# A change to a kernel

A Trainium2 kernel in raw Bass for eight cores. Each change is traced through the code before it is run; then its result is given, and at the end why.

## The inputs

From the reference program:

~~~python
kernel_name = 'mk_conv_seq_d1_conv_nchw192_8aa788'
_drawn_inputs = setup_inputs
def setup_inputs(seed: int = 0):
    np.random.seed(seed)
    _w = jnp.asarray
    def _rec_inputs():
        import jax
        import jax.numpy as jnp
        _gk = jax.random.key(seed)
        x = -0.0001538 + 1 * jax.random.normal(jax.random.fold_in(_gk, 1), (8, 192, 64, 64), jnp.float32)
        return x
    x = _rec_inputs()
    def _L0_conv_setup():
        import jax, jax.numpy as jnp
        import numpy as np
        LATENT = 96
        RDK = LATENT ** 0.5
        key = jax.random.key(seed)
        k1, k2, k3, k4, k5 = jax.random.split(key, 5)
        B, C, H, W = (8, 192, 64, 64)
        x = jax.random.normal(k1, (B, C, H, W), dtype=jnp.float32)
        Wt = jax.random.normal(k2, (3 * LATENT, C), dtype=jnp.float32) * 0.05
        bt = jax.random.normal(k3, (3 * LATENT,), dtype=jnp.float32) * 0.05
        Wd = jax.random.normal(k4, (C, LATENT), dtype=jnp.float32) * 0.05
        bd = jax.random.normal(k5, (C,), dtype=jnp.float32) * 0.05
        return {'x': x, 'Wt': Wt, 'bt': bt, 'Wd': Wd, 'bd': bd}
    _L0_conv_all = _L0_conv_setup()
    _L0_conv_in = {k: v for k, v in _L0_conv_all.items() if k in ('Wt', 'bt', 'Wd', 'bd', )}
    del _L0_conv_all
    return {
        "x": x,
        "L0_conv_Wt": _L0_conv_in["Wt"],
        "L0_conv_bt": _L0_conv_in["bt"],
        "L0_conv_Wd": _L0_conv_in["Wd"],
        "L0_conv_bd": _L0_conv_in["bd"],
    }
def setup_inputs(seed=0):
    import zlib
    import numpy as np
    out = dict(_drawn_inputs(seed))
    spreads = {}
    factors = {'L0_conv_Wt': 4.226}
    for name, (base, spread) in spreads.items():
        noise = np.random.default_rng([zlib.crc32(name.encode()), seed]).standard_normal(out[name].shape)
        drawn = base * np.exp(spread * noise) if base else spread * noise
        out[name] = jnp.asarray(drawn.astype(out[name].dtype))
    for name, factor in factors.items():
        out[name] = (out[name] * factor).astype(out[name].dtype)
    return out
~~~

## The kernel

This version passes the check below. Parts that the changes do not touch are left out, as marked.

~~~python
from contextlib import ExitStack
import numpy as np
import concourse.bass as bass
import concourse.mybir as mybir
from concourse.bass_utils import run_bass_kernel_spmd
F32 = mybir.dt.float32
F32R = mybir.dt.float32r
F16 = mybir.dt.float16
I32 = mybir.dt.int32
ALU = mybir.AluOpType
ACT = mybir.ActivationFunctionType
AX = mybir.AxisListType
P = 128
CHUNK = 512
def attention_conv_kernel(nc, x, x_parts, w_parts, wd, identity, out):
    C, N = x.shape
    L = wd.shape[0] - 1
    W3 = 3 * L
    R = C - P
    BIAS_LO = R + 32
    RB = BIAS_LO + 1
    HALVES = 2
    CH = C // HALVES
    CHUNKS = N // CHUNK
    QT = N // P
    KT = CHUNK // P
    MAXES = KT * CHUNKS
    V2 = 2 * L + 1
    ACC_STRIDE = CHUNK // 2
    HALF = CHUNK // 2
    END_ORDER = (1, 0)
    SCALE = float(L) ** -0.5
    P_SCALE_LOG = 10
    P_SHIFT = P_SCALE_LOG * float(np.log(2.0))
    QK_TOP_LOG = 11
    V_TOP_LOG = 14
    ROW_LOG = 15
    LS = L + 2
    LEAST = 2.0 ** -40
    EXPONENT_BITS = 0x7F800000
    KINDS = "qvk"
    S_RING = 3
    M_RING = 2
    P_RING = 5
    LAG = 2
    FIRST_QB = 2
    PASSES = [(0, 0, KT * FIRST_QB), (0, KT * FIRST_QB, QT)] + [(c, 0, QT) for c in range(1, CHUNKS)]
    LAST_PASS = len(PASSES) - 1
    BASE = [sum(end - first for _, first, end in PASSES[:p]) for p in range(len(PASSES) + 1)]
    TILES = BASE[-1]
    MAX_BASE = [b for b in BASE]
    PASS_OF = [p for p, (_, first, end) in enumerate(PASSES) for _ in range(first, end)]
    QK = [(name[0], int(name[1:])) for name in "k0 q0 q1 q2 q3 q4 q5 q6 q7 k1 k2 k3 k4 k5 k6 k7".split()]
    FROM_PSUM = 3
    TILE_BANK = {"k0": "s0", "q0": "s1", "q1": "s2", "q2": "a0", "q3": "a1", "q4": "a0", "q5": "a1", "q6": "a0",
                 "q7": "a1"}
    Y_USES = [(name[0], int(name[1:])) for name in "v0 v1 k1 k2 k3 k4 v2 v3 f0 v4 v5 v6 v7 k5 k6 k7".split()]
    Y_AT = {(0, 0): ("k", 2), (0, 2): ("k", 3), (0, 4): ("k", 4), (0, 6): ("v", 2),
            (1, 1): ("v", 3), (1, 5): ("v", 4), (1, 9): ("v", 5), (1, 13): ("v", 6), (1, 17): ("v", 7),
            (1, 21): ("k", 5), (2, 5): ("k", 6), (2, 10): ("k", 7)}
    WD_AT = (1, 19)
    FACTOR_AT = (1, 3)
    EARLY_MAXES = 4
    MAX_AT = []
    for p in range(LAST_PASS):
        pairs = (BASE[p + 1] - BASE[p]) // 2
        first, end = (0, pairs - 1) if p == 0 else (1, pairs - 2)
        start = EARLY_MAXES if p == 0 else 0
        due = BASE[p + 2] - BASE[p + 1] - start
        MAX_AT.append({2 * (first + i): range(start + i * due // (end - first), start + (i + 1) * due // (end - first))
                       for i in range(end - first)})
    JOIN_AT = [2 * (BASE[1] - BASE[0]) // 2 - 1] + [BASE[p + 1] - BASE[p] - 4 for p in range(1, LAST_PASS)]
    def maxima_at(p, r):
        due = MAX_AT[p].get(r - r % 2, ()) if p < LAST_PASS else ()
        return due[r % 2:r % 2 + 1], due[2:] if r % 2 else ()
    TURN_AT = [QT - 8] * LAST_PASS + [6]
    PROJECT_AT = [[QT - 5, QT - 1]] * LAST_PASS + [[10, 13]]
    y_view = out.rearrange("(h c) n -> c h n", h=HALVES)
    x_view = x.rearrange("(h c) n -> c h n", h=HALVES)
    ctx = ExitStack()
    with ctx:
        def sb(name, shape, dt=F32):
            return ctx.enter_context(nc.sbuf_tensor(name, shape, dt))
        def bank(name):
            return ctx.enter_context(nc.psum_tensor(name, [P, CHUNK], F32))
        def sem(name):
            return ctx.enter_context(nc.semaphore(name))
        x_stage = sb("x_stage", [P, CHUNKS, 2, CHUNK])
        x_hi = sb("x_hi", [P, CHUNKS, 2, CHUNK], F32R)
        x_lo = sb("x_lo", [P, CHUNKS, 2, CHUNK], F32R)
        w_in = sb("w_in", [P, 3, W3])
        wd_in = sb("wd_in", [L + 1, C])
        wa_hi = sb("wa_hi", [P, W3], F32R)
        wa_lo = sb("wa_lo", [P, W3], F32R)
        wb_mix = sb("wb_mix", [P, W3], F32R)
        wb_bias = sb("wb_bias", [RB, W3], F32R)
        wd_hi = sb("wd_hi", [L + 1, C], F32R)
        wd_lo = sb("wd_lo", [L + 1, C], F32R)
        ident = sb("ident", [P, P])
# ... lines 100 to 106 left out
        stat_diag = sb("stat_diag", [P, 7])
        stat_all = sb("stat_all", [P, 7])
        bound = sb("bound", [P, 3])
        inverse_bound = sb("inverse_bound", [P, 3])
        to_half = sb("to_half", [P, 3])
        v_power = sb("v_power", [P, 1])
        s_scale = sb("s_scale", [P, 1])
        q_hi = sb("q_hi", [LS, N], F16)
        q_lo = sb("q_lo", [L, N], F16)
        k_hi = sb("k_hi", [LS, N + CHUNK], F16)
        k_lo = sb("k_lo", [L, N], F16)
        v_all = sb("v_all", [L, N])
        v_ops = sb("v_ops", [P, QT, V2 + 1], F16)
        v_copied = sb("v_copied", [P, KT, L])
        copied = sb("copied", [L, 3, CHUNK])
        part_max = sb("part_max", [P, KT, CHUNKS])
        neg_max = sb("neg_max", [P, KT])
        max_rows = sb("max_rows", [P, 2, KT], F16)
        minus_row = sb("minus_row", [LS, 1], F16)
        first_factor = sb("first_factor", [P, KT])
        acc_first = sb("acc_first", [P, KT, V2])
        p_hi = sb("p_hi", [P, P_RING, CHUNK], F16)
        p_lo = sb("p_lo", [P, P_RING, CHUNK], F16)
        acc_sb = sb("acc_sb", [P, KT, V2])
        inverse = sb("inverse", [P, KT])
        att = sb("att", [P, KT, L + 1])
        att_hi = sb("att_hi", [L + 1, CHUNK], F32R)
        att_lo = sb("att_lo", [L + 1, CHUNK], F32R)
        y_sb = sb("y_sb", [CH, HALVES, CHUNK])
        wa_in, wb_in, bias_in = (w_in[:, i, :] for i in range(3))
        s_bank = [bank(f"s_bank{i}") for i in range(S_RING)]
        acc_bank = [bank(f"acc_bank{i}") for i in range(2)]
        y_bank = bank("y_bank")
        m_bank = [bank(f"m_bank{i}") for i in range(M_RING)]
        by_name = {"s0": s_bank[0], "s1": s_bank[1], "s2": s_bank[2], "a0": acc_bank[0], "a1": acc_bank[1]}
        end_s_bank = m_bank
        end_turn_bank = [y_bank, m_bank[0]]
        end_y_bank = [s_bank[0:2], [s_bank[2], m_bank[1]]]
        wa_landed = sem("wa_landed")
        wb_landed = sem("wb_landed")
        bias_landed = sem("bias_landed")
        wd_landed = sem("wd_landed")
        ident_in = sem("ident_in")
        bias_rows = sem("bias_rows")
        x_ones_set = sem("x_ones_set")
        columns_set = sem("columns_set")
        w_hi_done = sem("w_hi_done")
# ... lines 154 to 168 left out
        tile_lo_done = sem("tile_lo_done")
        tile_copied = sem("tile_copied")
        copy_lo_done = sem("copy_lo_done")
        v_turned = sem("v_turned")
        v_hi_done = sem("v_hi_done")
        v_copy_done = sem("v_copy_done")
        v_lo_done = sem("v_lo_done")
        wd_scaled = sem("wd_scaled")
        wd_hi_done = sem("wd_hi_done")
        wd_done = sem("wd_done")
        max_made = sem("max_made")
        max_taken = sem("max_taken")
        max_joined = sem("max_joined")
        max_rows_done = sem("max_rows_done")
        max_row_in = sem("max_row_in")
        keys_again = sem("keys_again")
        factor_made = sem("factor_made")
        factor_done = sem("factor_done")
        first_joined = sem("first_joined")
        first_added = sem("first_added")
        s_made = sem("s_made")
        p_done = sem("p_done")
        p_lo_done = sem("p_lo_done")
        pv_done = sem("pv_done")
        acc_out = [sem("acc_out0"), sem("acc_out1")]
        inverse_done = sem("inverse_done")
        acc_joined = sem("acc_joined")
        att_done = sem("att_done")
        att_turned = sem("att_turned")
        att_hi_done = sem("att_hi_done")
        att_lo_done = sem("att_lo_done")
        y_made = sem("y_made")
        x_res_in = sem("x_res_in")
        y_done = sem("y_done")
        y_out = sem("y_out")
        end_s_made = sem("end_s_made")
        end_p_done = sem("end_p_done")
        end_p_lo_done = sem("end_p_lo_done")
        end_pv_done = sem("end_pv_done")
        end_inverse_done = sem("end_inverse_done")
        end_scaled = sem("end_scaled")
        end_scaled_2 = sem("end_scaled_2")
        end_joined = sem("end_joined")
        end_turned = sem("end_turned")
        end_hi_done = sem("end_hi_done")
        end_lo_done = sem("end_lo_done")
        end_made = sem("end_made")
        end_done = sem("end_done")
        HALVES_KNOWN = 7
        S_SCALE_KNOWN = 8
        V_POWER_KNOWN = 9
        def half_cols(a):
            return slice(a * HALF, (a + 1) * HALF)
        def end_sums(s, c0, c1):
            return acc_bank[s // 2][:, (s % 2) * ACC_STRIDE + c0:(s % 2) * ACC_STRIDE + c1]
        def cols(j):
            return slice(j * CHUNK, (j + 1) * CHUNK)
        def pass_cols(p):
            return cols(p)
        def max_cols(p):
            return cols(0 if p <= 1 else p)
        def tile_bank(kind, i):
            name = f"{kind}{i}"
            return by_name[TILE_BANK[name]] if name in TILE_BANK else y_bank
        def wait_qk(eng, kind, i):
            u = QK.index((kind, i))
            if u < FROM_PSUM:
                eng.wait_ge(tile_lo_done, u + 1)
            else:
                eng.wait_ge(copy_lo_done, u - FROM_PSUM + 1)
        def wait_y_free(eng, kind, i):
            at = Y_USES.index((kind, i))
            if at == 0:
                eng.wait_ge(scale_step, 3)
            elif Y_USES[at - 1][0] == "v":
                eng.wait_ge(v_copy_done, Y_USES[at - 1][1] + 1)
            elif Y_USES[at - 1][0] == "f":
                eng.wait_ge(factor_done, 1)
            else:
                eng.wait_ge(tile_copied, QK.index(Y_USES[at - 1]) - FROM_PSUM + 1)
        block = ctx.enter_context(nc.Block())
        @block.sync
        def _(sp):
            def load_x(j):
                for part in range(2):
                    sp.dma_start(x_stage[:, j, part, :], x_parts[:, part, cols(j)]).then_inc(x_in[part][j], 16)
            def move_max_rows(p):
                sp.wait_ge(max_rows_done, 2 * p + 2)
                for r in range(2):
                    row = k_hi[L + r:L + r + 1, pass_cols(p)].rearrange("o (p t) -> o p t", t=KT)
                    sp.dma_start(row, max_rows[:, r, :]).then_inc(max_row_in, 16)
            def load_x_res(c):
                if c >= 1:
                    sp.wait_ge(y_out, 16 * HALVES * c)
                sp.dma_start(y_sb[:, :, :], x_view[:, :, cols(c)]).then_inc(x_res_in, 16)
            def store_y(c):
                for h in range(HALVES):
                    sp.wait_ge(y_done, HALVES * c + h + 1)
                    sp.dma_start(y_view[:, h, cols(c)], y_sb[:, h, :]).then_inc(y_out, 16)
# ... lines 268 to 284 left out
            for n, a in enumerate(END_ORDER):
                for h in range(HALVES):
                    sp.wait_ge(end_done, HALVES * n + h + 1)
                    at = slice((CHUNKS - 1) * CHUNK + a * HALF, (CHUNKS - 1) * CHUNK + (a + 1) * HALF)
                    sp.dma_start(y_view[:, h, at], y_sb[:, h, half_cols(a)]).then_inc(y_out, 16)
            sp.wait_ge(y_out, 16 * HALVES * (CHUNKS + 1))
        @block.gpsimd
        def _(pool):
            nc.gpsimd.memset(ones[:, :], 1.0).then_inc(columns_set, 1)
            nc.gpsimd.memset(stats[:, :], 0.0).then_inc(columns_set, 1)
            pool.wait_ge(columns_set, 2)
            nc.gpsimd.memset(x_lo[R:RB, :, 1, :].bitcast(F32), 1.0).then_inc(x_ones_set, 1)
            for j in range(CHUNKS):
                pool.wait_ge(x_hi_done, 2 * j + 1)
                if j == 0:
                    pool.wait_ge(x_ones_set, 1)
                nc.gpsimd.tensor_tensor(x_lo[:, j, 0, :], x_stage[:, j, 0, :], x_hi[:, j, 0, :], ALU.subtract)\
                    .then_inc(xa_lo_done, 1)
            pool.wait_ge(xa_lo_done, CHUNKS)
            nc.gpsimd.memset(v_ops[:, :, L:L + 1], 1.0).then_inc(columns_set, 1)
            pool.wait_ge(columns_set, 3)
            nc.gpsimd.memset(q_hi[L:LS, :], 2.0 ** ROW_LOG).then_inc(columns_set, 1)
            pool.wait_ge(columns_set, 4)
            nc.gpsimd.memset(minus_row[L:LS, :], -2.0 ** ROW_LOG).then_inc(columns_set, 1)
            pool.wait_ge(columns_set, 5)
            def copy_lo(u):
                kind, i = QK[u]
                n = u - FROM_PSUM
                hi, lo = (q_hi, q_lo) if kind == "q" else (k_hi, k_lo)
                at = max_cols(i + 1) if kind == "k" else cols(i)
                pool.wait_ge(tile_copied, n + 1)
                nc.gpsimd.tensor_tensor(lo[:, cols(i)], copied[:, n % 3, :], hi[0:L, at], ALU.subtract)\
                    .then_inc(copy_lo_done, 1)
            def copied_v_lo(i):
                tiles = slice(i * KT, (i + 1) * KT)
                pool.wait_ge(v_copy_done, i + 1)
                nc.gpsimd.tensor_tensor(v_ops[:, tiles, L + 1:V2], v_copied[:, :, :], v_ops[:, tiles, 0:L],
                                        ALU.subtract).then_inc(v_lo_done, 1)
            copied_v_lo(0)
            for u in range(FROM_PSUM, QK.index(("q", 6))):
                copy_lo(u)
            copied_v_lo(1)
            for u in range(QK.index(("q", 6)), QK.index(("k", 1))):
                copy_lo(u)
            for kind, i in Y_USES[2:Y_USES.index(("v", 7))]:
                if kind == "f":
                    continue
                if kind == "v":
                    copied_v_lo(i)
                else:
                    copy_lo(QK.index((kind, i)))
                if (kind, i) == ("v", 2):
                    for half in range(2):
                        pool.wait_ge(acc_out[half], 1)
                    nc.gpsimd.tensor_tensor(acc_first[:, :, 0:L], acc_first[:, :, 0:L], acc_first[:, :, L + 1:V2],
                                            ALU.add).then_inc(first_joined, 1)
                    pool.wait_ge(wd_landed, 16)
                    pool.wait_ge(scale_step, V_POWER_KNOWN)
                    nc.gpsimd.tensor_tensor(wd_in[0:L, :], wd_in[0:L, :], v_power[0:L, :].broadcast_to([L, C]),
                                            ALU.mult).then_inc(wd_scaled, 1)
                if (kind, i) == ("v", 5):
                    pool.wait_ge(first_joined, 1)
                    pool.wait_ge(factor_done, 1)
                    nc.gpsimd.tensor_tensor(acc_first[:, :, 0:L + 1], acc_first[:, :, 0:L + 1],
                                            first_factor[:, :].unsqueeze(2).broadcast_to([P, KT, L + 1]), ALU.mult)\
                        .then_inc(first_joined, 1)
            copied_v_lo(CHUNKS - 1)
            pool.wait_ge(wd_scaled, 1)
            pool.wait_ge(wd_hi_done, 1)
            nc.gpsimd.tensor_tensor(wd_lo[:, :], wd_in[:, :], wd_hi[:, :], ALU.subtract).then_inc(wd_done, 1)
            copy_lo(QK.index(("k", 5)))
            for c in range(CHUNKS - 1):
                if c == 1:
                    copy_lo(QK.index(("k", 6)))
                    copy_lo(QK.index(("k", 7)))
                for half in range(2):
                    pool.wait_ge(acc_out[half], c + 2)
                nc.gpsimd.tensor_tensor(acc_sb[:, :, 0:L], acc_sb[:, :, 0:L], acc_sb[:, :, L + 1:V2], ALU.add)\
                    .then_inc(acc_joined, 1)
                pool.wait_ge(acc_joined, c + 1)
                if c == 0:
                    pool.wait_ge(first_joined, 2)
                    nc.gpsimd.tensor_tensor(acc_sb[:, :, 0:L + 1], acc_sb[:, :, 0:L + 1], acc_first[:, :, 0:L + 1],
                                            ALU.add).then_inc(first_added, 1)
                    pool.wait_ge(first_added, 1)
                pool.wait_ge(inverse_done, c + 1)
                if c >= 1:
                    pool.wait_ge(att_turned, c)
                nc.gpsimd.tensor_tensor(att[:, :, :], acc_sb[:, :, 0:L + 1],
                                        inverse[:, :].unsqueeze(2).broadcast_to([P, KT, L + 1]), ALU.mult)\
                    .then_inc(att_done, 1)
        @block.tensor
        def _(pe):
            def max_product(p, n):
                number = MAX_BASE[p] + n
                kt, qb = n % KT, PASSES[p][1] // KT + n // KT
                if p <= 1 and kt == 0:
                    pe.wait_ge(tile_hi_done, QK.index(("q", qb)) + 1)
                if p >= 2 and n == 0:
                    pe.wait_ge(tile_hi_done, QK.index(("k", p - 1)) + 1)
                if number < M_RING:
                    pe.wait_ge(v_out, CHUNKS - M_RING + number + 1)
# ... lines 387 to 391 left out
            def make_tile(kind, i):
                s = slice(KINDS.index(kind) * L, (KINDS.index(kind) + 1) * L)
                first = (kind, i) == ("v", 0)
                if kind == "v":
# ... lines 396 to 398 left out
                else:
                    o = tile_bank(kind, i)[0:L, :]
                    if kind == "k" and i >= 1:
                        wait_y_free(pe, kind, i)
                    elif kind == "q" and i >= 4:
                        pe.wait_ge(tile_copied, QK.index(("q", i - 2)) - FROM_PSUM + 1)
                if first:
                    pe.wait_ge(w_hi_done, 1)
# ... lines 407 to 423 left out
            def turn_stats():
                pe.wait_ge(ident_in, 16)
                pe.wait_ge(columns_set, 2)
                pe.wait_ge(stat_done, 5)
                nc.tensor.transpose(y_bank[:, 0:P], stats[:, :], ident[:, :]).then_inc(stat_turned, 1)
            def spread_stats():
                pe.wait_ge(scale_step, 2)
                nc.tensor.matmul(y_bank[:, P:P + 7], ones[:, :], stat_diag[:, :], start=True, stop=True)\
                    .then_inc(stat_spread, 1)
            def turn_v(i):
                pe.wait_ge(v_out, i + 1)
                wait_y_free(pe, "v", i)
                for t in range(KT):
                    q = slice(i * CHUNK + t * P, i * CHUNK + (t + 1) * P)
                    last = nc.tensor.transpose(y_bank[:, t * L:(t + 1) * L], v_all[:, q], ident[0:L, 0:L])
                last.then_inc(v_turned, 1)
            def first_drop():
                wait_y_free(pe, "f", 0)
                for s in range(KT):
                    for p, sign in ((1, q_hi[L:LS, 0:1]), (0, minus_row[L:LS, :])):
                        keys = slice(pass_cols(p).start + s * P, pass_cols(p).start + (s + 1) * P)
                        last = nc.tensor.matmul(y_bank[:, s:s + 1], k_hi[L:LS, keys], sign, start=p == 1, stop=p == 0)
                last.then_inc(factor_made, 1)
            def lo_scores(g):
                p = PASS_OF[g]
                c, first, _ = PASSES[p]
                t = first + g - BASE[p]
                if g >= S_RING:
                    pe.wait_ge(p_lo_done, g - S_RING + 1)
                else:
                    pe.wait_ge(tile_lo_done, g + 1)
                if g == BASE[p]:
                    wait_qk(pe, "k", c)
                    if p == 1:
                        pe.wait_ge(keys_again, 16)
                if c == 0 and t % KT == 0:
                    wait_qk(pe, "q", t // KT)
                q = slice(t * P, (t + 1) * P)
                dst = s_bank[g % S_RING][:, :]
                nc.tensor.matmul(dst, q_hi[0:L, q], k_lo[:, cols(c)], start=True, stop=False)
                nc.tensor.matmul(dst, q_lo[:, q], k_hi[0:L, pass_cols(p)], start=False, stop=False)
            def hi_scores(g):
                p = PASS_OF[g]
                t = PASSES[p][1] + g - BASE[p]
                if g == 0:
                    pe.wait_ge(columns_set, 5)
                if g == BASE[p]:
                    pe.wait_ge(max_row_in, 32 * (p + 1))
                q = slice(t * P, (t + 1) * P)
                dst = s_bank[g % S_RING][:, :]
                nc.tensor.matmul(dst, q_hi[:, q], k_hi[:, pass_cols(p)], start=False, stop=True).then_inc(s_made, 1)
            def last_scores():
                pe.wait_ge(max_taken, MAXES * CHUNKS)
                c = CHUNKS - 1
                q = slice((QT - 1) * P, QT * P)
                k_at = pass_cols(LAST_PASS)
                for a in END_ORDER:
                    dst = end_s_bank[a][:, 0:HALF]
                    lo = slice(c * CHUNK + a * HALF, c * CHUNK + (a + 1) * HALF)
                    hi = slice(k_at.start + a * HALF, k_at.start + (a + 1) * HALF)
                    nc.tensor.matmul(dst, q_hi[0:L, q], k_lo[:, lo], start=True, stop=False)
                    nc.tensor.matmul(dst, q_lo[:, q], k_hi[0:L, hi], start=False, stop=False)
                    nc.tensor.matmul(dst, q_hi[:, q], k_hi[:, hi], start=False, stop=True).then_inc(end_s_made, 1)
            def key_sums(g, s):
                p = PASS_OF[g]
                t = PASSES[p][1] + g - BASE[p]
                starts, stops = g == BASE[p], g == BASE[p + 1] - 1
                k = slice(s * P, (s + 1) * P)
                a = (s % 2) * ACC_STRIDE
                hi = (p_hi, V2)
                lo = (p_lo, L + 1)
                for part, (parts, width) in enumerate((hi, lo) if starts else (lo, hi)):
                    last = nc.tensor.matmul(acc_bank[s // 2][:, a:a + width], parts[:, g % P_RING, k],
                                            v_ops[:, t, 0:width], start=(starts and s % 2 == 0 and part == 0),
                                            stop=(stops and s % 2 == 1 and part == 1), skip_group_check=True)
                return last
            def add_pv(g):
                p = PASS_OF[g]
                t = PASSES[p][1] + g - BASE[p]
                if p <= 1 and t % KT == 0:
                    pe.wait_ge(v_lo_done, t // KT + 1)
                if g == 0:
                    pe.wait_ge(tile_copied, QK.index(("q", 7)) - FROM_PSUM + 1)
                if g == BASE[p] and p >= 1:
                    for half in range(2):
                        pe.wait_ge(acc_out[half], p)
                pe.wait_ge(p_lo_done, g + 1)
                for s in range(KT):
                    last = key_sums(g, s)
                last.then_inc(pv_done, 1)
            def add_last_pv():
                for n, a in enumerate(END_ORDER):
                    pe.wait_ge(end_p_lo_done, n + 1)
                    for s in range(2 * a, 2 * a + 2):
                        last = key_sums(TILES - 1, s)
                    last.then_inc(end_pv_done, 1)
            def turn_att(c):
                pe.wait_ge(att_done, c + 1)
                if c == 0:
                    pe.wait_ge(tile_copied, len(QK) - FROM_PSUM)
                else:
                    pe.wait_ge(y_done, HALVES * c)
                for s in range(KT):
                    last = nc.tensor.transpose(y_bank[0:L + 1, s * P:(s + 1) * P], att[:, s, :], ident[:, :])
                last.then_inc(att_turned, 1)
            def project(c, h):
                if h == 0:
                    pe.wait_ge(att_lo_done, c + 1)
                    if c == 0:
                        pe.wait_ge(wd_done, 1)
                else:
                    pe.wait_ge(y_done, HALVES * c + h)
                s = slice(h * CH, (h + 1) * CH)
                o = y_bank[0:CH, :]
                nc.tensor.matmul(o, wd_hi[:, s], att_hi[:, :], start=True, stop=False)
                nc.tensor.matmul(o, wd_lo[:, s], att_hi[:, :], start=False, stop=False)
                nc.tensor.matmul(o, wd_hi[:, s], att_lo[:, :], start=False, stop=True).then_inc(y_made, 1)
# ... lines 541 to 574 left out
            for g0 in range(0, TILES, 2):
# ... lines 576 to 579 left out
                for g in scored:
                    r = g - BASE[p]
                    if g == TILES - 1:
                        last_scores()
# ... lines 584 to 596 left out
                    if p >= 2:
                        if r == TURN_AT[p]:
                            turn_att(p - 2)
                        if r in PROJECT_AT[p]:
                            project(p - 2, PROJECT_AT[p].index(r))
                for g in (g0, g0 + 1):
                    if g >= LAG:
                        add_pv(g - LAG)
                    for n in maxima_at(p, g - BASE[p])[1]:
                        max_product(p + 1, n)
            for g in range(TILES - LAG, TILES - 1):
# ... lines 608 to 628 left out
        def _(act):
            exp_scale = nc.scalar.alloc_register("exp_scale")
            def split_x(j, part):
                act.wait_ge(x_in[part][j], 16)
                nc.scalar.activation(x_hi[:, j, part, :], x_stage[:, j, part, :], ACT.Copy).then_inc(x_hi_done, 1)
            def v_to_sbuf(i):
                act.wait_ge(v_made, i + 1)
                nc.scalar.activation(v_all[:, cols(i)], m_bank[i % M_RING][0:L, :], ACT.Copy).then_inc(v_out, 1)
            def tile_hi(kind, i):
                u = QK.index((kind, i))
                act.wait_ge(tile_made, u + 1)
                kind_at = KINDS.index(kind)
                src = tile_bank(kind, i)[0:L, :]
                dst = q_hi[0:L, cols(i)] if kind == "q" else k_hi[0:L, max_cols(i + 1)]
                scale = to_half[0:L, kind_at:kind_at + 1]
                nc.scalar.activation(dst, src, ACT.Copy, scale=scale).then_inc(tile_hi_done, 1)
                if u >= FROM_PSUM:
                    n = u - FROM_PSUM
                    if n >= 3:
                        act.wait_ge(copy_lo_done, n - 2)
                    nc.scalar.activation(copied[:, n % 3, :], src, ACT.Copy, scale=scale).then_inc(tile_copied, 1)
            def turned_v_hi(i):
                act.wait_ge(v_turned, i + 1)
                src = y_bank[:, 0:KT * L].rearrange("p (t l) -> p t l", t=KT)
                scale = to_half[:, 1:2]
                nc.scalar.activation(v_ops[:, i * KT:(i + 1) * KT, 0:L], src, ACT.Copy, scale=scale)\
                    .then_inc(v_hi_done, 1)
                if i >= 1:
                    act.wait_ge(v_lo_done, i)
                nc.scalar.activation(v_copied[:, :, :], src, ACT.Copy, scale=scale).then_inc(v_copy_done, 1)
            def acc_to_sbuf(p):
                act.wait_ge(pv_done, BASE[p + 1])
                if p >= 2:
                    act.wait_ge(att_done, p - 1)
                dst = acc_sb if p >= 1 else acc_first
                nc.scalar.activation(dst[:, 0:2, :],
                                     acc_bank[0][:, :].rearrange("p (s v) -> p s v", s=2)[:, :, 0:V2], ACT.Copy)\
                    .then_inc(acc_out[0], 1)
            def turned_att_hi(c):
                act.wait_ge(att_turned, c + 1)
                if c >= 1:
                    act.wait_ge(y_made, HALVES * c)
                nc.scalar.activation(att_hi[:, :], y_bank[0:L + 1, :], ACT.Copy).then_inc(att_hi_done, 1)
            def exponentials(g):
                act.wait_ge(s_made, g + 1)
                if g >= P_RING:
                    act.wait_ge(pv_done, g - P_RING + 1)
                s = s_bank[g % S_RING][:, :]
                nc.scalar.activation(p_hi[:, g % P_RING, :], s, ACT.Exp, bias=P_SHIFT, scale=exp_scale)
                nc.scalar.activation(s, s, ACT.Exp, bias=P_SHIFT, scale=exp_scale).then_inc(p_done, 1)
            def last_exponentials():
                g = TILES - 1
                act.wait_ge(pv_done, g - P_RING + 1)
                for n, a in enumerate(END_ORDER):
                    act.wait_ge(end_s_made, n + 1)
                    s = end_s_bank[a][:, 0:HALF]
                    nc.scalar.activation(p_hi[:, g % P_RING, half_cols(a)], s, ACT.Exp, bias=P_SHIFT, scale=exp_scale)
                    nc.scalar.activation(s, s, ACT.Exp, bias=P_SHIFT, scale=exp_scale).then_inc(end_p_done, 1)
            nc.scalar.dma_start(w_in[:, 1, :], w_parts[:, 1, :]).then_inc(wb_landed, 16)
            nc.scalar.dma_start(w_in[R:RB, 2, :], w_parts[R:RB, 2, :]).then_inc(bias_landed, 16)
            act.wait_ge(columns_set, 1)
            nc.scalar.activation(warm[:, :], ones[:, 0:1], ACT.Exp)
            act.wait_ge(wa_landed, 16)
            nc.scalar.activation(wa_hi[:, :], wa_in, ACT.Copy).then_inc(w_hi_done, 1)
            act.wait_ge(wb_landed, 16)
            nc.scalar.activation(wb_mix[:, :], wb_in, ACT.Copy).then_inc(w_hi_done, 1)
            for part in range(2):
                split_x(0, part)
            for j in range(1, CHUNKS):
                for part in range(2):
                    split_x(j, part)
                if j >= 2:
                    v_to_sbuf(j - 2)
            for i in range(CHUNKS - 2, CHUNKS):
                v_to_sbuf(i)
            act.wait_ge(scale_step, HALVES_KNOWN)
            tile_hi("k", 0)
            tile_hi("q", 0)
            tile_hi("q", 1)
            turned_v_hi(0)
            for i in range(2, 6):
                tile_hi("q", i)
            turned_v_hi(1)
            tile_hi("q", 6)
            tile_hi("q", 7)
            tile_hi("k", 1)
            act.wait_ge(scale_step, S_SCALE_KNOWN)
            nc.scalar.reg_load(exp_scale, s_scale[0:1, 0:1].bitcast(I32))
            for g in range(TILES):
                p = PASS_OF[g]
                r = g - BASE[p]
                if g == TILES - 1:
                    last_exponentials()
                else:
                    exponentials(g)
                if r == LAG - 1 and p >= 1:
                    acc_to_sbuf(p - 1)
                if (p, r) in Y_AT:
                    kind, i = Y_AT[p, r]
                    if kind == "v":
                        turned_v_hi(i)
                    else:
                        tile_hi(kind, i)
                if (p, r) == FACTOR_AT:
                    act.wait_ge(factor_made, 1)
                    nc.scalar.activation(first_factor[:, :], y_bank[:, 0:KT], ACT.Exp, scale=exp_scale)\
                        .then_inc(factor_done, 1)
                if (p, r) == WD_AT:
                    act.wait_ge(wd_scaled, 1)
                    nc.scalar.activation(wd_hi[:, :], wd_in[:, :], ACT.Copy).then_inc(wd_hi_done, 1)
                if p >= 2 and r == TURN_AT[p]:
                    turned_att_hi(p - 2)
            act.wait_ge(att_turned, CHUNKS - 1)
            act.wait_ge(end_inverse_done, 2)
            for s in range(2 * END_ORDER[1], 2 * END_ORDER[1] + 2):
                nc.scalar.activation(att[:, s, :], end_sums(s, 0, L + 1), ACT.Copy, scale=inverse[:, s:s + 1])\
                    .then_inc(end_scaled_2, 1)
            act.wait_ge(y_made, HALVES * (CHUNKS - 1))
            for n, a in enumerate(END_ORDER):
                act.wait_ge(end_turned, n + 1)
                nc.scalar.activation(att_hi[:, half_cols(a)], end_turn_bank[a][0:L + 1, 0:HALF], ACT.Copy)\
                    .then_inc(end_hi_done, 1)
        @block.vector
        def _(dve):
            def take_max(p, n):
                number = MAX_BASE[p] + n
                kt, qb = n % KT, PASSES[p][1] // KT + n // KT
                dve.wait_ge(max_made, number + 1)
                nc.vector.tensor_reduce(part_max[:, kt, qb:qb + 1], m_bank[number % M_RING][:, :], axis=AX.X,
                                        op=ALU.max).then_inc(max_taken, 1)
            def join_max(p):
                dve.wait_ge(max_taken, MAX_BASE[p + 1])
                nc.vector.tensor_reduce(neg_max[:, :], part_max[:, :, 0:PASSES[p][2] // KT], axis=AX.X, op=ALU.max,
                                        negate=True).then_inc(max_joined, 1)
            def split_max(p):
                dve.wait_ge(max_joined, p + 1)
                if p >= 1:
                    dve.wait_ge(max_row_in, 32 * p)
                nc.vector.tensor_scalar(max_rows[:, 0, :], neg_max[:, :], 2.0 ** -ROW_LOG, None, ALU.mult)\
                    .then_inc(max_rows_done, 1)
                dve.wait_ge(max_rows_done, 2 * p + 1)
                nc.vector.scalar_tensor_tensor(max_rows[:, 1, :], neg_max[:, :], 2.0 ** -ROW_LOG,
                                               max_rows[:, 0, :], ALU.mult, ALU.subtract).then_inc(max_rows_done, 1)
            def x_maximum(j):
                for part in range(2):
                    dve.wait_ge(x_in[part][j], 16)
                nc.vector.tensor_reduce(x_part_max[:, j:j + 1], x_stage[:, j, :, :], axis=AX.XY, op=ALU.max,
                                        apply_absolute_value=True).then_inc(x_max_done, 1)
# ... lines 777 to 793 left out
            def xb_lo(j):
                dve.wait_ge(x_hi_done, 2 * j + 2)
                nc.vector.tensor_tensor(x_lo[0:R, j, 1, :], x_stage[0:R, j, 1, :], x_hi[0:R, j, 1, :], ALU.subtract)\
                    .then_inc(xb_lo_done, 1)
            def x_all_maximum():
                dve.wait_ge(bound_part, 5)
                dve.wait_ge(x_max_done, CHUNKS)
                nc.vector.tensor_reduce(stats[:, 0:1], x_part_max[:, :], axis=AX.X, op=ALU.max).then_inc(stat_done, 2)
# ... lines 802 to 824 left out
            def held_lo(kind, i):
                u = QK.index((kind, i))
                hi, lo = (q_hi, q_lo) if kind == "q" else (k_hi, k_lo)
                kind_at = KINDS.index(kind)
                dve.wait_ge(tile_hi_done, u + 1)
                nc.vector.scalar_tensor_tensor(lo[:, cols(i)], tile_bank(kind, i)[0:L, :],
                                               to_half[0:L, kind_at:kind_at + 1], hi[0:L, cols(i)], ALU.mult,
                                               ALU.subtract).then_inc(tile_lo_done, 1)
            def acc_to_sbuf(p):
                dve.wait_ge(pv_done, BASE[p + 1])
                if p >= 2:
                    dve.wait_ge(att_done, p - 1)
                dst = acc_sb if p >= 1 else acc_first
                nc.vector.tensor_copy(dst[:, 2:4, :],
                                      acc_bank[1][:, :].rearrange("p (s v) -> p s v", s=2)[:, :, 0:V2])\
                    .then_inc(acc_out[1], 1)
            def invert(c):
                if c == 0:
                    dve.wait_ge(first_added, 1)
                else:
                    for half in range(2):
                        dve.wait_ge(acc_out[half], c + 2)
                nc.vector.reciprocal(inverse[:, :], acc_sb[:, :, L]).then_inc(inverse_done, 1)
            def turned_att_lo(c):
                dve.wait_ge(att_hi_done, c + 1)
                nc.vector.tensor_tensor(att_lo[:, :], y_bank[0:L + 1, :], att_hi[:, :], ALU.subtract)\
                    .then_inc(att_lo_done, 1)
            def add_x(c, h):
                if h == 0:
                    dve.wait_ge(x_res_in, 16 * (c + 1))
                dve.wait_ge(y_made, HALVES * c + h + 1)
                nc.vector.tensor_tensor(y_sb[:, h, :], y_bank[0:CH, :], y_sb[:, h, :], ALU.add).then_inc(y_done, 1)
            def lo_exponentials(g):
                dve.wait_ge(p_done, g + 1)
                nc.vector.tensor_tensor(p_lo[:, g % P_RING, :], s_bank[g % S_RING][:, :], p_hi[:, g % P_RING, :],
                                        ALU.subtract).then_inc(p_lo_done, 1)
            def last_lo_exponentials():
                g = TILES - 1
                for n, a in enumerate(END_ORDER):
                    dve.wait_ge(end_p_done, n + 1)
                    nc.vector.tensor_tensor(p_lo[:, g % P_RING, half_cols(a)], end_s_bank[a][:, 0:HALF],
                                            p_hi[:, g % P_RING, half_cols(a)], ALU.subtract).then_inc(end_p_lo_done, 1)
            nc.vector.memset(wb_bias[R:BIAS_LO, :].bitcast(F32), 0.0).then_inc(bias_rows, 1)
            dve.wait_ge(w_hi_done, 1)
            nc.vector.tensor_tensor(wa_lo[:, :], wa_in, wa_hi[:, :], ALU.subtract).then_inc(w_lo_done, 1)
            dve.wait_ge(wb_landed, 16)
            dve.wait_ge(bias_rows, 1)
# ... lines 872 to 875 left out
            dve.wait_ge(w_hi_done, 2)
            nc.vector.tensor_tensor(wb_mix[R:P, :], wb_in[R:P, :], wb_mix[R:P, :], ALU.subtract).then_inc(w_lo_done, 1)
            dve.wait_ge(bias_rows, 4)
            nc.vector.tensor_tensor(wb_bias[BIAS_LO:RB, :], bias_in[BIAS_LO:RB, :], wb_bias[BIAS_LO:RB, :],
                                    ALU.subtract).then_inc(w_lo_done, 1)
            for j in range(CHUNKS - 1):
                if j == 0:
# ... lines 883 to 889 left out
            xb_lo(CHUNKS - 1)
            find_scales()
            held_lo("k", 0)
            take_max(0, 0)
            take_max(0, 1)
            held_lo("q", 0)
            for n in range(2, KT * FIRST_QB):
                take_max(0, n)
            join_max(0)
            split_max(0)
            held_lo("q", 1)
            for n in range(EARLY_MAXES):
                take_max(1, n)
            for g in range(TILES):
                p = PASS_OF[g]
                r = g - BASE[p]
                for behind in maxima_at(p, r):
                    for n in behind:
                        take_max(p + 1, n)
                if r == LAG - 1 and p >= 1:
                    acc_to_sbuf(p - 1)
                if g == TILES - 1:
                    last_lo_exponentials()
                else:
                    lo_exponentials(g)
                if p < LAST_PASS and r == JOIN_AT[p]:
                    join_max(p + 1)
                    split_max(p + 1)
                if p >= 2:
                    if r == LAG + 1:
                        invert(p - 2)
                    if r == TURN_AT[p]:
                        turned_att_lo(p - 2)
                    if r in PROJECT_AT[p]:
                        add_x(p - 2, PROJECT_AT[p].index(r))
            dve.wait_ge(att_done, CHUNKS - 1)
            for n, a in enumerate(END_ORDER):
                dve.wait_ge(end_pv_done, n + 1)
                sums = acc_bank[a][:, :].rearrange("p (s v) -> p s v", s=2)[:, :, L]
                nc.vector.reciprocal(inverse[:, 2 * a:2 * a + 2], sums).then_inc(end_inverse_done, 1)
            dve.wait_ge(end_inverse_done, 1)
            for s in range(2 * END_ORDER[0], 2 * END_ORDER[0] + 2):
                nc.vector.tensor_scalar(att[:, s, :], end_sums(s, 0, L + 1), inverse[:, s:s + 1], None, ALU.mult)\
                    .then_inc(end_scaled, 1)
            for n, a in enumerate(END_ORDER):
                for s in range(2 * a, 2 * a + 2):
                    if n == 0:
# ... lines 937 to 941 left out
            for n, a in enumerate(END_ORDER):
                dve.wait_ge(end_hi_done, n + 1)
                nc.vector.tensor_tensor(att_lo[:, half_cols(a)], end_turn_bank[a][0:L + 1, 0:HALF],
                                        att_hi[:, half_cols(a)], ALU.subtract).then_inc(end_lo_done, 1)
            dve.wait_ge(x_res_in, 16 * CHUNKS)
            for n, a in enumerate(END_ORDER):
# ... lines 948 to 951 left out
def build_program(C, N, L):
    nc = bass.Bass("TRN2", target_bir_lowering=False)
    shapes = {"x": [C, N], "x_parts": [P, 2, N], "w_parts": [P, 3, 3 * L], "wd": [L + 1, C], "identity": [P, P]}
    args = [nc.dram_tensor(n, s, F32, kind="ExternalInput").ap() for n, s in shapes.items()]
    out = nc.dram_tensor("y", [C, N], F32, kind="ExternalOutput").ap()
    attention_conv_kernel(nc, *args, out)
    return nc
def in_parts(rows):
    return np.stack([rows[:P], np.concatenate([rows[P:], rows[P:]])], axis=1)
def kernel(x, L0_conv_Wt, L0_conv_bt, L0_conv_Wd, L0_conv_bd):
    x = np.asarray(x)
    w, bt, wd, bd = (np.asarray(a) for a in (L0_conv_Wt, L0_conv_bt, L0_conv_Wd, L0_conv_bd))
    B, C, H, W = x.shape
    pixels = np.ascontiguousarray(x.reshape(B, C, H * W))
    bias = np.broadcast_to(bt, (P, 1, bt.shape[0]))
    shared = {
        "w_parts": np.ascontiguousarray(np.concatenate([in_parts(w.T), bias], axis=1)),
        "wd": np.ascontiguousarray(np.concatenate([wd.T, bd[None]])),
        "identity": np.eye(P, dtype=np.float32),
# ... lines 971 to 976 left out
~~~

## The check

Each version is built for the chip and then run in the instruction-level simulator with its race detector on. The run must end, and the outputs must be finite and agree with the reference within bounds. A version can fail by a data race, a semaphore race, a deadlock, NaN or inf, wrong values, a read of memory that it has not written, or a refusal by the build. The simulator fills memory that was never written with NaN and refuses most reads of bytes that still belong to an earlier tile.

## Change 1, to the kernel above

~~~diff
--- before.py
+++ after.py
@@ -73,6 +73,8 @@
     def maxima_at(p, r):
         due = MAX_AT[p].get(r - r % 2, ()) if p < LAST_PASS else ()
         return due[r % 2:r % 2 + 1], due[2:] if r % 2 else ()
+    POOL_LO = list(range(BASE[1]))
+    POOL_BEHIND = {("k", 2): [0], ("k", 3): [1, 2], ("k", 4): [3, 4], ("v", 2): [5, 6]}
     TURN_AT = [QT - 8] * LAST_PASS + [6]
     PROJECT_AT = [[QT - 5, QT - 1]] * LAST_PASS + [[10, 13]]
     y_view = out.rearrange("(h c) n -> c h n", h=HALVES)
@@ -127,6 +129,7 @@
         acc_first = sb("acc_first", [P, KT, V2])
         p_hi = sb("p_hi", [P, P_RING, CHUNK], F16)
         p_lo = sb("p_lo", [P, P_RING, CHUNK], F16)
+        p_full = sb("p_full", [P, 2, CHUNK])
         acc_sb = sb("acc_sb", [P, KT, V2])
         inverse = sb("inverse", [P, KT])
         att = sb("att", [P, KT, L + 1])
@@ -189,6 +192,7 @@
         s_made = sem("s_made")
         p_done = sem("p_done")
         p_lo_done = sem("p_lo_done")
+        pool_lo_done = sem("pool_lo_done")
         pv_done = sem("pv_done")
         acc_out = [sem("acc_out0"), sem("acc_out1")]
         inverse_done = sem("inverse_done")
@@ -236,6 +240,16 @@
                 eng.wait_ge(tile_lo_done, u + 1)
             else:
                 eng.wait_ge(copy_lo_done, u - FROM_PSUM + 1)
+        def wait_s_free(eng, g):
+            if g in POOL_LO:
+                eng.wait_ge(p_done, g + 1)
+            else:
+                eng.wait_ge(p_lo_done, g + 1 - sum(h <= g for h in POOL_LO))
+        def wait_p_lo(eng, g):
+            if g in POOL_LO:
+                eng.wait_ge(pool_lo_done, POOL_LO.index(g) + 1)
+            else:
+                eng.wait_ge(p_lo_done, g + 1 - sum(h <= g for h in POOL_LO))
         def wait_y_free(eng, kind, i):
             at = Y_USES.index((kind, i))
             if at == 0:
@@ -326,14 +340,23 @@
             copied_v_lo(1)
             for u in range(QK.index(("q", 6)), QK.index(("k", 1))):
                 copy_lo(u)
+            def pool_lo(g):
+                n = POOL_LO.index(g)
+                pool.wait_ge(p_done, g + 1)
+                nc.gpsimd.tensor_tensor(p_lo[:, g % P_RING, :], p_full[:, n % 2, :], p_hi[:, g % P_RING, :],
+                                        ALU.subtract).then_inc(pool_lo_done, 1)
             for kind, i in Y_USES[2:Y_USES.index(("v", 7))]:
                 if kind == "f":
                     continue
+                if (kind, i) in POOL_BEHIND:
+                    for g in POOL_BEHIND[kind, i]:
+                        pool_lo(g)
                 if kind == "v":
                     copied_v_lo(i)
                 else:
                     copy_lo(QK.index((kind, i)))
                 if (kind, i) == ("v", 2):
+                    pool_lo(POOL_LO[-1])
                     for half in range(2):
                         pool.wait_ge(acc_out[half], 1)
                     nc.gpsimd.tensor_tensor(acc_first[:, :, 0:L], acc_first[:, :, 0:L], acc_first[:, :, L + 1:V2],
@@ -449,7 +472,7 @@
                 c, first, _ = PASSES[p]
                 t = first + g - BASE[p]
                 if g >= S_RING:
-                    pe.wait_ge(p_lo_done, g - S_RING + 1)
+                    wait_s_free(pe, g - S_RING)
                 else:
                     pe.wait_ge(tile_lo_done, g + 1)
                 if g == BASE[p]:
@@ -507,7 +530,7 @@
                 if g == BASE[p] and p >= 1:
                     for half in range(2):
                         pe.wait_ge(acc_out[half], p)
-                pe.wait_ge(p_lo_done, g + 1)
+                wait_p_lo(pe, g)
                 for s in range(KT):
                     last = key_sums(g, s)
                 last.then_inc(pv_done, 1)
@@ -675,7 +698,14 @@
                     act.wait_ge(pv_done, g - P_RING + 1)
                 s = s_bank[g % S_RING][:, :]
                 nc.scalar.activation(p_hi[:, g % P_RING, :], s, ACT.Exp, bias=P_SHIFT, scale=exp_scale)
-                nc.scalar.activation(s, s, ACT.Exp, bias=P_SHIFT, scale=exp_scale).then_inc(p_done, 1)
+                if g in POOL_LO:
+                    n = POOL_LO.index(g)
+                    if n >= 2:
+                        act.wait_ge(pool_lo_done, n - 1)
+                    full = p_full[:, n % 2, :]
+                else:
+                    full = s
+                nc.scalar.activation(full, s, ACT.Exp, bias=P_SHIFT, scale=exp_scale).then_inc(p_done, 1)
             def last_exponentials():
                 g = TILES - 1
                 act.wait_ge(pv_done, g - P_RING + 1)
@@ -705,8 +735,9 @@
             tile_hi("k", 0)
             tile_hi("q", 0)
             tile_hi("q", 1)
+            tile_hi("q", 2)
             turned_v_hi(0)
-            for i in range(2, 6):
+            for i in range(3, 6):
                 tile_hi("q", i)
             turned_v_hi(1)
             tile_hi("q", 6)
@@ -910,7 +941,7 @@
                     acc_to_sbuf(p - 1)
                 if g == TILES - 1:
                     last_lo_exponentials()
-                else:
+                elif g not in POOL_LO:
                     lo_exponentials(g)
                 if p < LAST_PASS and r == JOIN_AT[p]:
                     join_max(p + 1)
~~~

### Trace

1. The hunks, in order.
- `POOL_LO` = list(range(BASE[1])), `POOL_BEHIND` for k2, k3, k4, v2.
- `p_full`: [128, 2, 512] fp32, SBUF.
- Semaphore `pool_lo_done`.
- `wait_s_free` and `wait_p_lo`: `p_done`, `pool_lo_done`, or a shifted `p_lo_done`.
- Pool: `pool_lo(g)` among `copy_lo`/`copied_v_lo`, and tile 7 after `copied_v_lo(2)`.
- PE: `lo_scores` frees `s_bank` through `wait_s_free`; `add_pv` uses `wait_p_lo`.
- ACT: the second Exp goes to `p_full[n % 2]` for pool tiles, with a `pool_lo_done` wait.
- ACT: `tile_hi("q", 2)` moves ahead of `turned_v_hi(0)`.
- DVE: skips `lo_exponentials` for pool tiles.

2. Constants. L=96, N=4096, CHUNKS=8, QT=32, KT=4. PASSES starts (0,0,8), (0,8,32), (1,0,32); BASE = 0, 8, 32, 64, ..., 256. `POOL_LO` is 0..7. `POOL_BEHIND` lists 0..6 once each and `pool_lo(POOL_LO[-1])` adds 7, so the pool order is ascending and its count n+1 identifies tile n.

3. Space. `p_full` adds 4096 bytes per partition. The printed tensors: x_stage/x_hi/x_lo 98304; w_in 3456; wd_in 768; four weight tensors 4608; wd_hi/lo 1536; ident 512; seven small ones 100; q_hi, q_lo, k_lo 24576; k_hi 9216; v_all 16384; v_ops 12416; v_copied 1536; copied 6144; part_max 128; neg_max to first_factor 50; acc_first and acc_sb 6176; p_hi and p_lo 10240; p_full 4096; inverse 16; att 1552; att_hi/lo 4096; y_sb 4096. The sum is 210006. The Trainium skill's SBUF page gives 224 minus 16 = 208 KiB, 212992 bytes. The omitted declarations include `ones`, `stats`, `warm`, `x_part_max`: if `stats` and `ones` are [P, P], as the transpose and full-sized spread suggest, about 1060 more, giving 211066. About 1.9 KB is left for the rest and alignment. Tight; no printed line exceeds the limit, but the full total cannot be formed.

4. Operand legality of `pool_lo`. Output p_lo F16, inputs p_full fp32 and p_hi F16, all SBUF, 128 partitions by 512. That is the type mix of `copy_lo`. GpSimd cannot reach PSUM, and the tile that formerly lay in `s_bank` now reaches it through `p_full`. Every input is in SBUF, so this is legal.

5. Is `p_full` written before it is read? ACT writes `p_full[:, n % 2, :]` and increments `p_done`; pool waits `p_done >= g + 1`. ACT is a strict FIFO, and the earlier p_hi Exp precedes the increment just as it does for the DVE subtraction. The read is covered.

6. Reuse of `p_full`. n=2 writes slot 0, last read by pool_lo(0); ACT waits pool_lo_done >= 1. n=3 waits 2. n=7 waits 6, so pool_lo(5) has finished with slot 1. Each wait matches the required reader exactly.

7. Can the ACT and Pool waits form a cycle? ACT: exp 0, k2, exp 1, exp 2, k3, exp 3, exp 4, k4, exp 5, exp 6, v2, exp 7. Pool: k1, lo 0, k2, lo 1, lo 2, k3, lo 3, lo 4, k4, lo 5, lo 6, v2, lo 7.
Exp 2 needs lo 0, which needs copy_lo(k1) and exp 0. Exp 3 needs lo 1, behind copy_lo(k2); tile_hi(k2) follows exp 0. Exp 4 needs lo 2, which needs exp 2. Exp 5 needs lo 3, behind copy_lo(k3), issued by ACT after exp 2. Exp 6 needs lo 4. Exp 7 needs lo 5, behind k4, issued after exp 4. No edge points forward.

8. The reverse waits in `tile_hi`: k4 has n=9 and needs copy_lo_done >= 7, k1's copy, the first item of the pool loop. turned_v_hi(2) needs v_lo_done >= 2, copied_v_lo(1), earlier still. Both are met.

9. Can PE block on `add_pv` before supplying a tile the pool needs? add_pv(3) comes in g0=4 and needs lo 3, behind k3. add_pv(5) in g0=6 needs lo 5, behind k4. add_pv(7) in g0=8 needs lo 7, behind v2, whose ACT use is at r=6. The lines placing these tiles in PE's score loop are left out, but the printed end of that loop puts its work before the `add_pv` loop. If each tile is issued with its Y_AT round, every tile is ahead of the dependent add. The placement itself cannot be checked.

10. The accumulator drain. Pool waits `acc_out[half] >= 1`, which needs pv_done 8 and hence lo 7. lo 7 is issued directly before that wait. ACT's acc_to_sbuf(0) comes after exp 9, before v3. Exp 8 needs pv_done 4 and exp 9 needs 5. No cycle closes through it.

11. Reuse of `s_bank`. lo_scores(3) waits p_done 1; both Exps reading s0 are then complete, and neither DVE nor Pool reads it. lo_scores(10) waits p_done 8. lo_scores(11) frees tile 8: p_lo_done >= 9 - 8 = 1, DVE's first increment. g=254 in `add_pv` waits 255 - 8 = 247, exactly what DVE makes for tiles 8..254. The final tile uses `end_p_lo_done`. No printed wait on the old `p_lo_done` count survives; the omitted end of PE cannot be checked.

12. Rings p_hi and p_lo. exp 5 waits pv_done 1, and add_pv(0) waits pool_lo_done 1, so slot 0 has been read by both Pool and PE. pool_lo(5) inherits this through p_done 6. At the engine change, tile 8 uses slot 3: ACT waits pv_done 4, whose add waited pool_lo_done 4; DVE then waits p_done 9. The Pool-to-DVE write order is carried.

13. Moved `tile_hi("q", 2)`. tile_hi_done still counts in order k0, q0, q1, q2. It waits tile_made 4; make_tile has no printed buffer wait for q2. It has n=0, so no copy_lo wait. turned_v_hi(0) still precedes q5, which needs copy_lo_done 1 behind copied_v_lo(0). Could PE's q2 wait for v_copy_done 1? Only if turn_v(1) were issued before q2; that order is left out, but q4 and q5 were produced before turned_v_hi(1) on ACT, and nothing printed suggests it.

14. DVE loses the p_done waits for g 0..7. take_max keeps `max_made`; join_max(1) at r=7 keeps max_taken 32; split_max(1) keeps max_row_in 32; acc_to_sbuf(0) waits pv_done 8 itself. neg_max and part_max are reused only on DVE, behind its own waits on `max_taken` and `max_joined`, which stay. None relied on the removed waits across engines.

15. Weighing. No fault was found. The riskiest new access is ACT's overwrite of `p_full`, closed by `act.wait_ge(pool_lo_done, n - 1)`; PSUM freeing is closed by `eng.wait_ge(p_done, g + 1)`. Residual risks are the unseen PE order, where a deadlock could hide, and the narrow SBUF margin. The forecast is that this version passes.

Verdict before the run: it passes the check (chance of passing: 82 in 100).

### Result

The version passed the check.

## Why change 1 passed

A near version deadlocked:

~~~text
DeadlockException: Deadlock detected!
simulate(): machine quiescent with 5 timeline(s) still parked — deadlock:
  Core 0: ACT waits for PE, PE waits for PL, PL waits for ACT.
  Core 0: ACT is stuck at I-4793 (EventSemaphore, just before kernel.py:686): pv_done (Sem163) is 7 and must be >= 8. PE I-732 (Matmult, kernel.py:518) would add 1, but comes 8 instructions after I-724, where PE is stuck; 247 more instructions would add to it.
  Core 0: PE is stuck at I-724 (EventSemaphore, just before kernel.py:518): pool_lo_done (Sem162) is 7 and must be >= 8. PL I-223 (TensorTensor, kernel.py:346) would add 1, but comes 7 instructions after I-216, where PL is stuck.
[cut]
~~~

From that version to this one:

~~~diff
--- before.py
+++ after.py
@@ -75,5 +75,5 @@
         return due[r % 2:r % 2 + 1], due[2:] if r % 2 else ()
     POOL_LO = list(range(BASE[1]))
-    POOL_BEHIND = {("k", 2): [0], ("k", 3): [1, 2], ("k", 4): [3, 4], ("v", 2): [5, 6], ("v", 3): [7]}
+    POOL_BEHIND = {("k", 2): [0], ("k", 3): [1, 2], ("k", 4): [3, 4], ("v", 2): [5, 6]}
     TURN_AT = [QT - 8] * LAST_PASS + [6]
     PROJECT_AT = [[QT - 5, QT - 1]] * LAST_PASS + [[10, 13]]
@@ -357,4 +357,5 @@
                     copy_lo(QK.index((kind, i)))
                 if (kind, i) == ("v", 2):
+                    pool_lo(POOL_LO[-1])
                     for half in range(2):
                         pool.wait_ge(acc_out[half], 1)
~~~

The change moves the low part of tiles 0 to 7 to Pool, so `add_pv(7)` now waits for the eighth `pool_lo_done`. The tightest place is Pool's drain of the first accumulator. After `("v", 2)` Pool runs `pool.wait_ge(acc_out[half], 1)`. ACT and DVE give those counts in `acc_to_sbuf(0)`, behind `wait_ge(pv_done, BASE[p + 1])`, which is 8. The eighth `pv_done` comes from `add_pv(7)`. Pool must therefore issue tile 7 before it waits for `acc_out`, and `pool_lo(POOL_LO[-1])` does so.

The near version kept tile 7 under `("v", 3): [7]`, after that wait. Its message closes the ring: ACT has `pv_done` 7 and needs 8, PE has `pool_lo_done` 7 and needs 8, and Pool is parked 7 instructions before the TensorTensor that would add it. The printed part of the message does not name Pool's semaphore, but the code fixes it: in the near version the tile 7 TensorTensor comes exactly 7 instructions after `pool.wait_ge(acc_out[0], 1)`, and ACT alone increments `acc_out[0]`. The deciding rule comes from the code: a queue stopped at a wait cannot issue the later instruction that the wait depends on.

The data hazards hold too. `act.wait_ge(pool_lo_done, n - 1)` guards the two `p_full` slots. `wait_s_free` can release `s_bank` on `p_done`, because Pool reads only `p_full` and `p_hi`. The version was not run on a chip.

The trace in hindsight. Step 10 decided it: `acc_out` needs `pv_done` 8, hence tile 7, which Pool issues directly before the wait; the near message confirms that chain. Steps 9 and 13 rested on PE lines left out, and step 3 on left-out declarations whose sizes it assumed. The pass settles those doubts for the build and the simulator: the tensors fit, and PE's order did not deadlock.

To carry over. When work is moved to another engine's queue, follow each wait already on that queue back through its producers, and check that no moved instruction they need is issued after that wait.
